# A change to a kernel

A Trainium2 kernel in raw Bass. Each change is traced through the code before it is run; then its result is given, and at the end why.

## The inputs

From the reference program:

~~~python
kernel_name = 'mk_dlrm_tower_d1_rec_r8_bf24d7'
~~~

The reference program's inputs, by name, type and shape:

~~~text
r_dense_features: float32 [512, 128]
ids: int32 [512, 26]
tbl_0: float32 [1000, 128]
tbl_1: float32 [12500, 128]
tbl_2: float32 [1250, 128]
tbl_3: float32 [1250, 128]
tbl_4: float32 [1250, 128]
tbl_5: float32 [1250, 128]
tbl_6: float32 [1000, 128]
tbl_7: float32 [12500, 128]
tbl_8: float32 [1000, 128]
tbl_9: float32 [1250, 128]
tbl_10: float32 [1000, 128]
tbl_11: float32 [1000, 128]
tbl_12: float32 [12500, 128]
tbl_13: float32 [125000, 128]
tbl_14: float32 [12500, 128]
tbl_15: float32 [1000, 128]
tbl_16: float32 [12500, 128]
tbl_17: float32 [1000, 128]
tbl_18: float32 [12500, 128]
tbl_19: float32 [12500, 128]
tbl_20: float32 [1000, 128]
tbl_21: float32 [1000, 128]
tbl_22: float32 [12500, 128]
tbl_23: float32 [1000, 128]
tbl_24: float32 [1000, 128]
tbl_25: float32 [1250, 128]
W_top1: float32 [607, 512]
b_top1: float32 [512]
W_top2: float32 [512, 256]
b_top2: float32 [256]
W_top3: float32 [256, 1]
~~~

## The kernel

This version passes the check below.

~~~python
from contextlib import ExitStack
import concourse.bass as bass
from concourse import mybir
F32 = mybir.dt.float32
F32R = mybir.dt.float32r
I32 = mybir.dt.int32
ALU = mybir.AluOpType
ACT = mybir.ActivationFunctionType
P = 128
QUAD = 32
QUADS = P // QUAD
BLOCKS = 2
SMALL = 6
SLOTS_PER_BANK = 4
WARM_UP = 11
T_BANKS = 2
PICK_CHUNKS = 8
DVE_CHUNKS = 6
MAX_PICKED = 9
def dlrm_tower(nc, dense, ids, pick_ids, pick_tables, tables, w_pairs, w_dense, b1, w2, b2, w3, out):
    B, D = dense.shape
    NG = len(tables)
    NP, V, _ = pick_tables.shape
    NP -= 1
    PV = V // PICK_CHUNKS
    SLOTS = 1 + NG
    NF = SLOTS + NP
    ND = (NF - 1) // 2
    KP, KC, H1 = w_pairs.shape
    FC = NF // KC
    NW = FC + ND - 1
    H2 = w2.shape[1]
    N1, N2 = H1 // P, H2 // P
    NH = N1 // 2
    TILES = B // P
    NQ = -(-SLOTS // SLOTS_PER_BANK)
    RUN = P // QUADS // BLOCKS
    assert D == P and B == 512 and NF % 2 == 1 and NF <= QUAD and KP == FC * ND and RUN * QUAD == 512
    assert V % PICK_CHUNKS == 0 and PV <= P and NP % 2 == 1 and NP >= 5
    assert TILES == 4 and NQ == 5 and N1 % 2 == 0 and N2 == 2
    gram_dram = [[nc.dram_tensor(f"gram_dram{i}_{c}", (FC, NW, P), F32, kind="Internal").ap() for c in range(KC)]
                 for i in range(2)]
    with ExitStack() as ctx:
        def sb(name, shape, dt=F32):
            return ctx.enter_context(nc.sbuf_tensor(name, shape, dt))
        def psum(name, shape):
            return ctx.enter_context(nc.psum_tensor(name, shape, F32))
        def sem(name):
            return ctx.enter_context(nc.semaphore(name))
        table = [sb(f"table{i}", [PV, PICK_CHUNKS, D]) for i in range(2)]
        table_hi = [sb(f"table_hi{i}", [PV, PICK_CHUNKS, D], F32R) for i in range(2)]
        table_lo = [sb(f"table_lo{i}", [PV, PICK_CHUNKS, D], F32R) for i in range(2)]
        wanted = sb("wanted", [PV, NP + 1, B], I32)
        row_number = sb("row_number", [PV, PICK_CHUNKS])
        distance = sb("distance", [PV, PICK_CHUNKS - DVE_CHUNKS, B])
        row_negated = sb("row_negated", [PV, PICK_CHUNKS])
        onehot = [sb(f"onehot{i}", [PV, PICK_CHUNKS, B], F32R) for i in range(2)]
        picked_t = sb("picked_t", [P, NP, B])
        shared_t = sb("shared_t", [P, B // 2])
        ids_sb = sb("ids_sb", [P, TILES, NG], I32)
        rows = [sb(f"rows{i}", [P, SLOTS, D]) for i in range(2)]
        identity = sb("identity", [P, P])
        feat_t = [sb(f"feat_t{i}", [P, P, QUAD]) for i in range(2)]
        dense_t = sb("dense_t", [P, TILES, P])
        gram = [sb(f"gram{i}", [NF, NF, P]) for i in range(2)]
        pairs = [sb(f"pairs{i}", [KP, KC, P]) for i in range(2)]
        w_pairs_sb = sb("w_pairs_sb", [KP, KC, H1])
        w_dense_sb = sb("w_dense_sb", [P, 2, H1])
        w_dense_sum = sb("w_dense_sum", [P, H1])
        w2_sb = sb("w2_sb", [P, N1, H2])
        w3_sb = sb("w3_sb", [P, N2])
        b1_sb = sb("b1_sb", [P, N1])
        b2_sb = sb("b2_sb", [P, N2])
        h1 = [sb(f"h1_{i}", [P, N1, P]) for i in range(2)]
        h2 = [sb(f"h2_{i}", [P, N2, P]) for i in range(2)]
        y_all = sb("y_all", [1, B])
        transposed_ps = [psum(f"transposed_ps{i}", [P, SLOTS_PER_BANK, P]) for i in range(T_BANKS)]
        last_gram_ps = transposed_ps[0][:].rearrange("p n s -> p (n s)")
        gram_ps = [psum(f"gram_ps{k}", [P, 512]) for k in range(BLOCKS)]
        h1_ps = [psum(f"h1_ps{i}", [P, B]) for i in range(2)]
        h2_ps = [psum(f"h2_ps{i}", [P, 2, P]) for i in range(2)]
        picked_ps = h1_ps
        table_loaded = [sem(f"table_loaded{i}") for i in range(2)]
        first_wanted_loaded = [sem(f"first_wanted_loaded{k}") for k in range(2)]
        wanted_loaded = sem("wanted_loaded")
        row_number_made = sem("row_number_made")
        hi_made = sem("hi_made")
        lo_made = sem("lo_made")
        onehot_made_dve = sem("onehot_made_dve")
        row_negated_made = sem("row_negated_made")
        distance_made = sem("distance_made")
        onehot_made_act = sem("onehot_made_act")
        picked = sem("picked")
        picked_copied = sem("picked_copied")
        picked_placed = sem("picked_placed")
        ids_loaded = sem("ids_loaded")
        dense_loaded = [sem(f"dense_loaded{i}") for i in range(2)]
        weights_loaded = sem("weights_loaded")
        identity_zeroed = sem("identity_zeroed")
        identity_made = sem("identity_made")
        gathered = [[sem(f"gathered{i}_{f}") for f in range(NG)] for i in range(2)]
        transposed = sem("transposed")
        evacuated = sem("evacuated")
        pads_zeroed = sem("pads_zeroed")
        weights_summed = sem("weights_summed")
        dense_t_made = sem("dense_t_made")
        gram_done = sem("gram_done")
        gram_copied_act = sem("gram_copied_act")
        gram_copied_dve = sem("gram_copied_dve")
        gram_written = [[sem(f"gram_written{i}_{c}") for c in range(KC)] for i in range(2)]
        pairs_read = [[sem(f"pairs_read{i}_{c}") for c in range(KC)] for i in range(2)]
        layer1_done = [sem(f"layer1_done{half}") for half in range(2)]
        layer2_done = [sem(f"layer2_done{half}") for half in range(2)]
        layer3_done = sem("layer3_done")
        h1_made_act = sem("h1_made_act")
        h1_made_dve = sem("h1_made_dve")
        h2_made_act = sem("h2_made_act")
        h2_made_dve = sem("h2_made_dve")
        y_made = sem("y_made")
        out_written = sem("out_written")
        def wait_after_first(engine, semaphore, count):
            if not isinstance(count, int) or count > 0:
                engine.wait_ge(semaphore, count)
        def gathered_slots(t):
            return SLOTS if t < TILES // 2 else SLOTS - 1
        def quartet(t, q):
            return list(range(SLOTS_PER_BANK * q, min(SLOTS_PER_BANK * (q + 1), gathered_slots(t))))
        def picked_samples(kk, i):
            return slice(B // 2 if isinstance(kk, int) and 2 * kk + i == NP else 0, B)
        def placings(t):
            return t + 2 + max(0, t - TILES // 2 + 1)
        def wait_wanted(engine, kk, i):
            if isinstance(kk, int) and kk == 0:
                engine.wait_ge(first_wanted_loaded[i], 16)
            elif i == 0:
                engine.wait_ge(wanted_loaded, 16 * kk)
        def dve_chunks(kk, i):
            return PICK_CHUNKS if isinstance(kk, int) and kk == 0 and i == 0 else DVE_CHUNKS
        def onehots_of_dve(kk, i, c):
            k = 2 * kk + i
            return c + 1 if isinstance(k, int) and k == 0 else DVE_CHUNKS * k + (PICK_CHUNKS - DVE_CHUNKS) + c + 1
        def blocks(t):
            if t < TILES - 1:
                return [(gram_ps[k], RUN * k, RUN) for k in range(BLOCKS)]
            return [(gram_ps[0], 0, RUN), (gram_ps[1], RUN, RUN - SMALL), (last_gram_ps, QUAD - SMALL, SMALL)]
        def gram_copy(t, k, j):
            bank, first, count = blocks(t)[k]
            source = bank[QUAD * j:QUAD * j + NF, 0:QUAD * count].rearrange("f (r g) -> f g r", g=QUAD)[:, 0:NF, :]
            return gram[t % 2][:, :, QUAD * j + first:QUAD * j + first + count], source
        block = ctx.enter_context(nc.Block())
        N_WEIGHT_DMAS = 6
        @block.sync
        def _(sp):
            def load_table(kk, i):
                k = 2 * kk + i
                wait_after_first(sp, lo_made, k - 1)
                sp.dma_start(table[i][:], pick_tables[bass.ds(k, 1), :, :].rearrange(
                    "o (p c) d -> p (o c) d", c=PICK_CHUNKS)).then_inc(table_loaded[i], 16)
            def load_first_wanted(k):
                sp.dma_start(wanted[:, k, :], pick_ids[k:k + 1, :].to_broadcast([PV, B])).then_inc(first_wanted_loaded[k], 16)
            def load_wanted(kk):
                wait_after_first(sp, wanted_loaded, 16 * (kk - 1))
                sp.dma_start(wanted[:, bass.ds(2 * kk, 2), :], pick_ids[bass.ds(2 * kk, 2), :].unsqueeze(0).to_broadcast(
                    [PV, 2, B])).then_inc(wanted_loaded, 16)
            def load_dense(t):
                if t > 1:
                    sp.wait_ge(transposed, NQ * (t - 2) + 1)
                sp.dma_start(rows[t % 2][:, 0, :], dense[t * P:(t + 1) * P, :]).then_inc(dense_loaded[t % 2], 16)
            def write_gram(t, c):
                i, rows_f, first = t % 2, slice(FC * c, FC * (c + 1)), FC * c + 1
                end = min(first + NW, NF)
                sp.dma_start(gram_dram[i][c][:, 0:end - first, :], gram[i][rows_f, first:end, :]).then_inc(gram_written[i][c], 16)
                if first + NW > NF:
                    sp.dma_start(gram_dram[i][c][:, NF - first:, :], gram[i][rows_f, 0:first + NW - NF, :]).then_inc(
                        gram_written[i][c], 16)
            sp.dma_start(ids_sb[:], ids.rearrange("(t p) f -> p t f", p=P)).then_inc(ids_loaded, 16)
            load_first_wanted(0)
            load_table(0, 0)
            load_table(0, 1)
            load_first_wanted(1)
            load_dense(0)
            load_wanted(1)
            load_dense(1)
            with sp.Fori(1, NP // 2 - 1) as kk:
                load_table(kk, 0)
                load_table(kk, 1)
                load_wanted(kk + 1)
            load_table(NP // 2 - 1, 0)
            load_table(NP // 2 - 1, 1)
            load_wanted(NP // 2)
            load_table(NP // 2, 0)
            load_table(NP // 2, 1)
            sp.dma_start(w_pairs_sb[:], w_pairs).then_inc(weights_loaded, 16)
            sp.dma_start(w_dense_sb[:], w_dense).then_inc(weights_loaded, 16)
            sp.dma_start(w2_sb[:], w2.rearrange("(c p) n -> p c n", p=P)).then_inc(weights_loaded, 16)
            sp.dma_start(w3_sb[:], w3).then_inc(weights_loaded, 16)
            sp.dma_start(b1_sb[:], b1).then_inc(weights_loaded, 16)
            sp.dma_start(b2_sb[:], b2).then_inc(weights_loaded, 16)
            for t in range(TILES):
                i = t % 2
                if t + 2 < TILES:
                    load_dense(t + 2)
                sp.wait_ge(gram_copied_act, BLOCKS * t + len(blocks(t)))
                sp.wait_ge(gram_copied_dve, BLOCKS * t + len(blocks(t)))
                for c in range(KC):
                    write_gram(t, c)
                for c in range(KC):
                    sp.wait_ge(gram_written[i][c], (16 if c == 0 else 32) * (t // 2 + 1))
                    src = bass.AP(tensor=gram_dram[i][c].tensor, offset=gram_dram[i][c].offset,
                                  ap=[[(NW + 1) * P, FC], [P, ND], [1, P]])
                    sp.dma_start(pairs[i][:, c, :], src).then_inc(pairs_read[i][c], 16)
            sp.wait_ge(y_made, TILES)
            sp.dma_start(out, y_all[:]).then_inc(out_written, 16)
            sp.wait_ge(out_written, 16)
        @block.gpsimd
        def _(pool):
            pool.iota(row_number[:], [[1, PICK_CHUNKS]], base=0, channel_multiplier=PICK_CHUNKS,
                      allow_small_or_imprecise_dtypes=True).then_inc(row_number_made, 1)
            pool.memset(identity[:], 0.0).then_inc(identity_zeroed, 1)
            pool.wait_ge(identity_zeroed, 1)
            pool.affine_select(out=identity[:], in_=identity[:], compare_op=ALU.not_equal, fill=1.0, base=0,
                               pattern=[[-1, P]], channel_multiplier=1).then_inc(identity_made, 1)
            pool.wait_ge(ids_loaded, 16)
            for t in range(TILES):
                for f in range(gathered_slots(t) - 1):
                    q = (f + 1) // SLOTS_PER_BANK
                    if t > 1 and (f == 0 or (f + 1) % SLOTS_PER_BANK == 0):
                        pool.wait_ge(transposed, NQ * (t - 2) + q + 1)
                    pool.indirect_dma_start(
                        rows[t % 2][:, f + 1, :], None, tables[f],
                        bass.IndirectOffsetOnAxis(ap=ids_sb[:, t, f:f + 1], axis=0)).then_inc(gathered[t % 2][f], 16)
        @block.tensor
        def _(pe):
            def pick_chunks(kk, i, part, chunks):
                samples = picked_samples(kk, i)
                for c in chunks:
                    last = nc.tensor.matmul(picked_ps[i][:, samples], part[i][:, c, :], onehot[i][:, c, samples],
                                            start=part is table_hi and c == 0,
                                            stop=part is table_lo and c == PICK_CHUNKS - 1)
                return last
            def pick_begin(kk, i):
                k = 2 * kk + i
                wait_after_first(pe, picked_copied, k - 1)
                pe.wait_ge(hi_made, k + 1)
                for c in range(dve_chunks(kk, i)):
                    pe.wait_ge(onehot_made_dve, onehots_of_dve(kk, i, c))
                    pick_chunks(kk, i, table_hi, [c])
            def pick_end(kk, i):
                k = 2 * kk + i
                pe.wait_ge(lo_made, k + 1)
                n = dve_chunks(kk, i)
                last = pick_chunks(kk, i, table_lo, range(n))
                if n < PICK_CHUNKS:
                    pe.wait_ge(onehot_made_act, k)
                    pick_chunks(kk, i, table_hi, range(n, PICK_CHUNKS))
                    last = pick_chunks(kk, i, table_lo, range(n, PICK_CHUNKS))
                last.then_inc(picked, 1)
            def transpose_quartet(t, q):
                m = NQ * t + q
                if m >= T_BANKS:
                    pe.wait_ge(evacuated, m - T_BANKS + 1)
                for n, slot in enumerate(quartet(t, q)):
                    if slot == 0:
                        pe.wait_ge(dense_loaded[t % 2], 16 * (t // 2 + 1))
                    else:
                        pe.wait_ge(gathered[t % 2][slot - 1], 16 * (t // 2 + 1))
                    last = nc.tensor.transpose(transposed_ps[m % T_BANKS][:, n, :], rows[t % 2][:, slot, :], identity[:])
                last.then_inc(transposed, 1)
            def gram_products(t, k):
                if k == 0:
                    pe.wait_ge(evacuated, NQ * (t + 1))
                    pe.wait_ge(picked_placed, placings(t))
                bank, first, count = blocks(t)[k]
                if t > 0 and k < BLOCKS:
                    pe.wait_ge(gram_copied_act, BLOCKS * (t - 1) + k + 1)
                    pe.wait_ge(gram_copied_dve, BLOCKS * (t - 1) + k + 1)
                for r in range(count):
                    for j in range(QUADS):
                        sample = QUAD * j + first + r
                        last = nc.tensor.matmul(
                            bank[QUAD * j:QUAD * (j + 1), r * QUAD:(r + 1) * QUAD],
                            feat_t[t % 2][:, sample, :], feat_t[t % 2][:, sample, :],
                            start=True, stop=True, tile_position=(0, QUAD * j))
                last.then_inc(gram_done, 1)
            def layer1_dense(t):
                if t > 0:
                    pe.wait_ge(h1_made_act, NH * t)
                    pe.wait_ge(h1_made_dve, NH * t)
                pe.wait_ge(dense_t_made, t + 1)
                for n in range(N1):
                    half, m = divmod(n, NH)
                    nc.tensor.matmul(h1_ps[half][:, m * P:(m + 1) * P], w_dense_sum[:, n * P:(n + 1) * P],
                                     dense_t[:, t, :], start=m == 0, stop=False, skip_group_check=True)
            def layer1_pairs(t, chunks=range(KC)):
                for c in chunks:
                    pe.wait_ge(pairs_read[t % 2][c], 16 * (t // 2 + 1))
                    for n in range(N1):
                        half, m = divmod(n, NH)
                        last = nc.tensor.matmul(h1_ps[half][:, m * P:(m + 1) * P], w_pairs_sb[:, c, n * P:(n + 1) * P],
                                                pairs[t % 2][:, c, :], start=False, stop=c == KC - 1, skip_group_check=True)
                        if c == KC - 1 and m == NH - 1:
                            last.then_inc(layer1_done[half], 1)
            def layer2_half(t, m):
                if t > 0:
                    pe.wait_ge(h2_made_dve if m else y_made, t)
                for n in range(N1):
                    if m == 0:
                        half, mm = divmod(n, NH)
                        pe.wait_ge(h1_made_dve if half else h1_made_act, NH * t + mm + 1)
                    last = nc.tensor.matmul(h2_ps[m][:, 0, :], w2_sb[:, n, m * P:(m + 1) * P], h1[t % 2][:, n, :],
                                            start=n == 0, stop=n == N1 - 1)
                last.then_inc(layer2_done[m], 1)
            def layer3(t):
                for m in range(N2):
                    pe.wait_ge(h2_made_dve if m else h2_made_act, t + 1)
                    last = nc.tensor.matmul(h2_ps[0][0:1, 1, :], w3_sb[:, m:m + 1], h2[t % 2][:, m, :],
                                            start=m == 0, stop=m == N2 - 1)
                last.then_inc(layer3_done, 1)
            pe.wait_ge(identity_made, 1)
            for _ in range(WARM_UP):
                nc.tensor.matmul(gram_ps[0][:, 0:P], identity[:], identity[:], start=True, stop=True)
            for i in range(2):
                pick_begin(0, i)
                pick_end(0, i)
            transpose_quartet(0, 0)
            transpose_quartet(0, 1)
            with pe.Fori(1, NP // 2) as kk:
                for i in range(2):
                    pick_begin(kk, i)
                    pick_end(kk, i)
            transpose_quartet(0, 2)
            transpose_quartet(0, 3)
            for i in range(2):
                pick_begin(NP // 2, i)
                pick_end(NP // 2, i)
            transpose_quartet(0, 4)
            transpose_quartet(1, 0)
            transpose_quartet(1, 1)
            pe.wait_ge(pads_zeroed, 2)
            gram_products(0, 0)
            transpose_quartet(1, 2)
            transpose_quartet(1, 3)
            gram_products(0, 1)
            transpose_quartet(1, 4)
            transpose_quartet(2, 0)
            gram_products(1, 0)
            transpose_quartet(2, 1)
            transpose_quartet(2, 2)
            gram_products(1, 1)
            transpose_quartet(2, 3)
            pe.wait_ge(weights_loaded, 16 * N_WEIGHT_DMAS)
            pe.wait_ge(weights_summed, 1)
            layer1_dense(0)
            layer1_pairs(0)
            transpose_quartet(2, 4)
            layer2_half(0, 0)
            layer2_half(0, 1)
            gram_products(2, 0)
            layer3(0)
            transpose_quartet(3, 0)
            transpose_quartet(3, 1)
            gram_products(2, 1)
            layer1_dense(1)
            layer1_pairs(1)
            transpose_quartet(3, 2)
            layer2_half(1, 0)
            layer2_half(1, 1)
            layer1_dense(2)
            layer3(1)
            transpose_quartet(3, 3)
            transpose_quartet(3, 4)
            layer1_pairs(2, [0])
            for k in range(len(blocks(3))):
                gram_products(3, k)
            layer1_pairs(2, range(1, KC))
            layer2_half(2, 0)
            layer2_half(2, 1)
            layer1_dense(3)
            layer3(2)
            layer1_pairs(3)
            layer2_half(3, 0)
            layer2_half(3, 1)
            layer3(3)
        @block.vector
        def _(dve):
            def prepare_pick(kk, i):
                k = 2 * kk + i
                wait_after_first(dve, picked, k - 1)
                wait_wanted(dve, kk, i)
                samples = picked_samples(kk, i)
                for c in range(dve_chunks(kk, i)):
                    dve.tensor_scalar(onehot[i][:, c, samples], wanted[:, bass.ds(k, 1), samples], row_number[:, c:c + 1], None,
                                      ALU.is_equal).then_inc(onehot_made_dve, 1)
                dve.wait_ge(hi_made, k + 1)
                dve.tensor_tensor(table_lo[i][:], table[i][:], table_hi[i][:].bitcast(F32), ALU.subtract).then_inc(lo_made, 1)
            def place_picked(t, first, end):
                dve.tensor_copy(feat_t[t % 2][:, :, SLOTS + first:SLOTS + end].rearrange("d s f -> d f s"),
                                picked_t[:, first:end, t * P:(t + 1) * P]).then_inc(picked_placed, 1)
            def place_shared(t):
                first = (t - TILES // 2) * P
                dve.tensor_copy(feat_t[t % 2][:, :, SLOTS - 1], shared_t[:, first:first + P]).then_inc(picked_placed, 1)
            def free_features(t):
                dve.wait_ge(gram_done, BLOCKS * (t - 1))
                dve.wait_ge(dense_t_made, t - 1)
            def copy_dense(t):
                dve.wait_ge(evacuated, NQ * t + 1)
                dve.tensor_copy(dense_t[:, t, :], feat_t[t % 2][:, :, 0]).then_inc(dense_t_made, 1)
            def evacuate(t, q):
                m, slots = NQ * t + q, quartet(t, q)
                dve.wait_ge(transposed, m + 1)
                dve.tensor_copy(feat_t[t % 2][:, :, slots[0]:slots[-1] + 1].rearrange("d s f -> d f s"),
                                transposed_ps[m % T_BANKS][:, 0:len(slots), :]).then_inc(evacuated, 1)
            def copy_gram(t, k):
                dve.wait_ge(gram_done, BLOCKS * t + k + 1)
                for j in range(QUADS // 2, QUADS):
                    last = dve.tensor_copy(*gram_copy(t, k, j))
                last.then_inc(gram_copied_dve, 1)
            def relu1(t):
                dve.wait_ge(layer1_done[1], t + 1)
                for n in range(NH, N1):
                    dve.tensor_scalar(h1[t % 2][:, n, :], h1_ps[1][:, (n - NH) * P:(n - NH + 1) * P],
                                      b1_sb[:, n:n + 1], 0.0, ALU.add, ALU.max).then_inc(h1_made_dve, 1)
            def relu2(t):
                dve.wait_ge(layer2_done[1], t + 1)
                dve.tensor_scalar(h2[t % 2][:, 1, :], h2_ps[1][:, 0, :], b2_sb[:, 1:2], 0.0,
                                  ALU.add, ALU.max).then_inc(h2_made_dve, 1)
            for i in range(2):
                dve.memset(feat_t[i][:, :, NF:QUAD], 0.0).then_inc(pads_zeroed, 1)
            dve.wait_ge(row_number_made, 1)
            prepare_pick(0, 0)
            prepare_pick(0, 1)
            with dve.Fori(1, NP // 2) as kk:
                prepare_pick(kk, 0)
                prepare_pick(kk, 1)
            evacuate(0, 0)
            evacuate(0, 1)
            copy_dense(0)
            prepare_pick(NP // 2, 0)
            prepare_pick(NP // 2, 1)
            evacuate(0, 2)
            evacuate(0, 3)
            dve.wait_ge(picked_copied, NP - 1)
            place_picked(0, 0, NP - 1)
            evacuate(0, 4)
            dve.wait_ge(picked_copied, NP)
            place_picked(0, NP - 1, NP)
            evacuate(1, 0)
            evacuate(1, 1)
            place_picked(1, 0, NP)
            dve.wait_ge(weights_loaded, 16 * N_WEIGHT_DMAS)
            dve.tensor_tensor(w_dense_sum[:], w_dense_sb[:, 0, :], w_dense_sb[:, 1, :], ALU.add).then_inc(weights_summed, 1)
            copy_gram(0, 0)
            evacuate(1, 2)
            evacuate(1, 3)
            copy_gram(0, 1)
            evacuate(1, 4)
            copy_dense(1)
            free_features(2)
            evacuate(2, 0)
            place_picked(2, 0, NP)
            dve.wait_ge(picked_copied, NP + 1)
            place_shared(2)
            copy_gram(1, 0)
            evacuate(2, 1)
            evacuate(2, 2)
            copy_gram(1, 1)
            evacuate(2, 3)
            relu1(0)
            evacuate(2, 4)
            copy_dense(2)
            relu2(0)
            free_features(3)
            place_picked(3, 0, NP)
            place_shared(3)
            copy_gram(2, 0)
            evacuate(3, 0)
            evacuate(3, 1)
            copy_gram(2, 1)
            relu1(1)
            evacuate(3, 2)
            relu2(1)
            evacuate(3, 3)
            evacuate(3, 4)
            copy_dense(3)
            for k in range(len(blocks(3))):
                copy_gram(3, k)
            relu1(2)
            relu2(2)
            relu1(3)
            relu2(3)
        @block.scalar
        def _(act):
            def high_part(kk, i):
                act.wait_ge(table_loaded[i], 16 * (kk + 1))
                nc.scalar.copy(table_hi[i][:], table[i][:]).then_inc(hi_made, 1)
            def make_onehot(kk, i):
                k = 2 * kk + i
                wait_after_first(act, onehot_made_act, k - 1)
                wait_wanted(act, kk, i)
                samples = picked_samples(kk, i)
                for c in range(DVE_CHUNKS, PICK_CHUNKS):
                    last = nc.scalar.activation(distance[:, c - DVE_CHUNKS, samples], wanted[:, bass.ds(k, 1), samples], ACT.Abs,
                                                bias=row_negated[:, c:c + 1])
                last.then_inc(distance_made, 1)
                act.wait_ge(distance_made, k)
                nc.scalar.activation(onehot[i][:, DVE_CHUNKS:, samples], distance[:, :, samples], ACT.Relu, bias=1.0,
                                     scale=-1.0).then_inc(onehot_made_act, 1)
            def copy_picked(k, i):
                act.wait_ge(picked, k + 1)
                nc.scalar.copy(picked_t[:, bass.ds(k, 1), :], picked_ps[i][:]).then_inc(picked_copied, 1)
            def copy_gram(t, k):
                act.wait_ge(gram_done, BLOCKS * t + k + 1)
                for j in range(QUADS // 2):
                    last = nc.scalar.copy(*gram_copy(t, k, j))
                last.then_inc(gram_copied_act, 1)
            def relu1(t):
                act.wait_ge(layer1_done[0], t + 1)
                for n in range(NH):
                    nc.scalar.activation(h1[t % 2][:, n, :], h1_ps[0][:, n * P:(n + 1) * P], ACT.Relu,
                                         bias=b1_sb[:, n:n + 1]).then_inc(h1_made_act, 1)
            def relu2(t):
                act.wait_ge(layer2_done[0], t + 1)
                nc.scalar.activation(h2[t % 2][:, 0, :], h2_ps[0][:, 0, :], ACT.Relu, bias=b2_sb[:, 0:1]).then_inc(h2_made_act, 1)
            def copy_y(t):
                act.wait_ge(layer3_done, t + 1)
                nc.scalar.copy(y_all[:, t * P:(t + 1) * P], h2_ps[0][0:1, 1, :]).then_inc(y_made, 1)
            act.wait_ge(row_number_made, 1)
            nc.scalar.activation(row_negated[:], row_number[:], ACT.Copy,
                                 scale=-1.0).then_inc(row_negated_made, 1)
            act.wait_ge(row_negated_made, 1)
            high_part(0, 0)
            high_part(0, 1)
            make_onehot(0, 1)
            with act.Fori(0, NP // 2 - 1) as kk:
                for i in range(2):
                    copy_picked(2 * kk + i, i)
                    high_part(kk + 1, i)
                    make_onehot(kk + 1, i)
            copy_picked(NP - 3, 0)
            high_part(NP // 2, 0)
            make_onehot(NP // 2, 0)
            copy_picked(NP - 2, 1)
            high_part(NP // 2, 1)
            make_onehot(NP // 2, 1)
            copy_picked(NP - 1, 0)
            act.wait_ge(picked, NP + 1)
            nc.scalar.copy(shared_t[:], picked_ps[1][:, picked_samples(NP // 2, 1)]).then_inc(picked_copied, 1)
            act.wait_ge(weights_loaded, 16 * N_WEIGHT_DMAS)
            for t in range(2):
                for k in range(BLOCKS):
                    copy_gram(t, k)
            relu1(0)
            relu2(0)
            copy_gram(2, 0)
            copy_y(0)
            copy_gram(2, 1)
            relu1(1)
            relu2(1)
            copy_y(1)
            for k in range(len(blocks(3))):
                copy_gram(3, k)
            relu1(2)
            relu2(2)
            copy_y(2)
            relu1(3)
            relu2(3)
            copy_y(3)
def kernel(**inputs):
    import numpy as np
    import concourse.bacc as bacc
    from concourse.bass_utils import run_bass_kernel_spmd
    ids = np.asarray(inputs["ids"])
    dense = np.ascontiguousarray(inputs["r_dense_features"])
    B, NS = ids.shape
    D = dense.shape[1]
    NF = NS + 1
    ND = (NF - 1) // 2
    KC = 3
    tables = [np.asarray(inputs[f"tbl_{n}"]) for n in range(NS)]
    small = [n for n in range(NS) if tables[n].shape[0] == 1000]
    picked, shared = small[:MAX_PICKED], small[MAX_PICKED]
    gathered = [n for n in range(NS) if n not in picked and n != shared] + [shared]
    feature = np.array([0] + [n + 1 for n in gathered + picked])
    first, second = np.triu_indices(NF, k=1)
    row_of = np.zeros((NF, NF), np.int64)
    row_of[first, second] = row_of[second, first] = D + np.arange(len(first))
    f = np.arange(NF)[:, None]
    order = row_of[feature[f], feature[(f + 1 + np.arange(ND)[None, :]) % NF]].reshape(KC, -1)
    w1 = np.asarray(inputs["W_top1"])
    arrays = {
        "dense": dense,
        "ids": np.ascontiguousarray(ids[:, gathered]),
        "pick_ids": np.ascontiguousarray(ids[:, picked + [shared]].T),
        "pick_tables": np.stack([tables[n] for n in picked + [shared]]),
        "w_pairs": np.ascontiguousarray(w1[order].transpose(1, 0, 2)),
        "w_dense": np.ascontiguousarray(np.stack([w1[:D], w1[D + len(first):]], axis=1)),
        "b1": np.ascontiguousarray(np.asarray(inputs["b_top1"]).reshape(-1, P).T),
        "w2": np.ascontiguousarray(inputs["W_top2"]),
        "b2": np.ascontiguousarray(np.asarray(inputs["b_top2"]).reshape(-1, P).T),
        "w3": np.ascontiguousarray(np.asarray(inputs["W_top3"]).reshape(-1, P).T),
    }
    for n in gathered:
        arrays[f"tbl_{n}"] = np.ascontiguousarray(tables[n])
    nc = bacc.Bacc("TRN2", target_bir_lowering=False, num_devices=1)
    ap = {n: nc.dram_tensor(n, a.shape, mybir.dt.from_np(a.dtype), kind="ExternalInput").ap()
          for n, a in arrays.items()}
    out = nc.dram_tensor("out", (1, B), F32, kind="ExternalOutput").ap()
    dlrm_tower(nc, ap["dense"], ap["ids"], ap["pick_ids"], ap["pick_tables"], [ap[f"tbl_{n}"] for n in gathered],
               ap["w_pairs"], ap["w_dense"], ap["b1"], ap["w2"], ap["b2"], ap["w3"], out)
    result = run_bass_kernel_spmd(nc, [arrays], core_ids=[0])
    return result.results[0]["out"].reshape(B, 1)
~~~

## The check

Each version is built for the chip and then run in the instruction-level simulator with its race detector on. The run must end, and the outputs must be finite and agree with the reference within bounds. A version can fail by a data race, a semaphore race, a deadlock, NaN or inf, wrong values, a read of memory that it has not written, or a refusal by the build. The simulator fills memory that was never written with NaN and refuses most reads of bytes that still belong to an earlier tile.

## Change 1, to the kernel above

~~~diff
--- before.py
+++ after.py
@@ -286,13 +286,15 @@
                 if t > 0:
                     pe.wait_ge(h1_made_act, NH * t)
                     pe.wait_ge(h1_made_dve, NH * t)
+                else:
+                    pe.wait_ge(picked_copied, NP + 1)
                 pe.wait_ge(dense_t_made, t + 1)
                 for n in range(N1):
                     half, m = divmod(n, NH)
                     nc.tensor.matmul(h1_ps[half][:, m * P:(m + 1) * P], w_dense_sum[:, n * P:(n + 1) * P],
                                      dense_t[:, t, :], start=m == 0, stop=False, skip_group_check=True)
-            def layer1_pairs(t, chunks=range(KC)):
-                for c in chunks:
+            def layer1_pairs(t):
+                for c in range(KC):
                     pe.wait_ge(pairs_read[t % 2][c], 16 * (t // 2 + 1))
                     for n in range(N1):
                         half, m = divmod(n, NH)
@@ -343,14 +345,14 @@
             gram_products(0, 1)
             transpose_quartet(1, 4)
             transpose_quartet(2, 0)
+            pe.wait_ge(weights_loaded, 16 * N_WEIGHT_DMAS)
+            pe.wait_ge(weights_summed, 1)
+            layer1_dense(0)
             gram_products(1, 0)
             transpose_quartet(2, 1)
             transpose_quartet(2, 2)
             gram_products(1, 1)
             transpose_quartet(2, 3)
-            pe.wait_ge(weights_loaded, 16 * N_WEIGHT_DMAS)
-            pe.wait_ge(weights_summed, 1)
-            layer1_dense(0)
             layer1_pairs(0)
             transpose_quartet(2, 4)
             layer2_half(0, 0)
@@ -365,14 +367,13 @@
             transpose_quartet(3, 2)
             layer2_half(1, 0)
             layer2_half(1, 1)
-            layer1_dense(2)
-            layer3(1)
             transpose_quartet(3, 3)
             transpose_quartet(3, 4)
-            layer1_pairs(2, [0])
+            layer1_dense(2)
             for k in range(len(blocks(3))):
                 gram_products(3, k)
-            layer1_pairs(2, range(1, KC))
+            layer3(1)
+            layer1_pairs(2)
             layer2_half(2, 0)
             layer2_half(2, 1)
             layer1_dense(3)
@@ -556,9 +557,9 @@
             copy_gram(2, 1)
             relu1(1)
             relu2(1)
-            copy_y(1)
             for k in range(len(blocks(3))):
                 copy_gram(3, k)
+            copy_y(1)
             relu1(2)
             relu2(2)
             copy_y(2)
~~~

### Trace

1. Hunks in order.
 - `layer1_dense`: for t = 0 adds `pe.wait_ge(picked_copied, NP + 1)`. It touches `picked_copied` and `h1_ps`, which is `picked_ps`.
 - `layer1_pairs`: loses its `chunks` argument and always runs `range(KC)`.
 - `layer1_dense(0)` and its two weight waits move ahead of `gram_products(1, 0)`; `layer1_pairs(0)` stays.
 - `layer1_dense(2)` moves after `transpose_quartet(3, 4)`; `layer3(1)` moves after the three `gram_products(3, k)`; `layer1_pairs(2)` runs whole, after `layer3(1)`.
 - ACT: `copy_y(1)` moves after the three `copy_gram(3, k)`.

2. Can `picked_copied` reach NP + 1? The ACT loop runs kk = 0 to NP//2 − 2, giving NP − 3 copies. Then come `copy_picked` of NP − 3, NP − 2 and NP − 1, which makes NP, and the `shared_t` copy adds one. The total is exactly NP + 1. ACT is the only incrementer and is strict FIFO per the Trainium skill's PSUM page. The copies wait on `picked`, whose matmuls precede on PE, so the wait is reachable.

3. Does `layer1_dense(0)` now overwrite `h1_ps` before the picks are read? The old position came after `transpose_quartet(2, 3)`, m = 13, which waits `evacuated` 12. That is `evacuate(2, 1)`, which follows the DVE wait `picked_copied, NP + 1`. The move loses this indirect order, since `transpose_quartet(2, 0)`, m = 10, waits only for 9. The added `else` wait restores it: both banks' ACT reads are finished, the `shared_t` read included.

4. Are its operands ready? `weights_loaded` and `weights_summed` moved with it. `dense_t_made` 1 comes from `copy_dense(0)`, early on DVE.
 Could the earlier wait form a cycle? DVE increments `weights_summed` after `place_picked(1, 0, NP)`, before `copy_gram(0, 0)`. That needs only transposes through (1, 1), already issued. PE's earlier `transpose_quartet(1, 4)`, m = 9, already needs `evacuated` 8, which is `evacuate(1, 2)`, later than `weights_summed` on DVE. SP issues the weight DMAs before its t loop, after waits on `lo_made` alone. No cycle.

5. Does the open group in `h1_ps` survive `gram_products(1, *)` and the transposes? Those write `gram_ps` and `transposed_ps`, separate 2 KiB tensors of 512 fp32. The PSUM page says `first_mm` clears bits only in the bank containing its output. Within each h1 bank `start=m == 0` is set once; later columns find clear bits and overwrite, then `layer1_pairs(0)` adds. The sum is intact.

6. `layer1_dense(2)`, later: it waits `h1_made_act` and `h1_made_dve` at 2·NH (`relu1(1)`) and `dense_t_made` 3 (`copy_dense(2)`). DVE does both before `evacuate(3, 2)`. The transposes now ahead of it, m = 18 and 19, wait `evacuated` 17 and 18; DVE reaches 18 after `relu1(1)`, whose `layer1_pairs(1)` is already issued. This settles too.

7. `gram_products(3, k)`: k = 0 waits `evacuated` 20 and `placings(3)` = 7. PE has issued every transpose, so DVE gets there; its `relu2(1)` needs only `layer2_half(1, 1)`, issued earlier. The third block uses `transposed_ps[0]`, last evacuated for m = 18, covered by 20. Gram copies of t = 2, counts 5 and 6, precede on ACT and DVE.

8. Does any reuse depend on the removed `layer1_pairs(2, [0])`? `copy_gram(3)` rewrites `gram[1]`, whose t = 1 DMA reads finished before `pairs_read[1][c]` reached 16, waited by `layer1_pairs(1)` ahead of these grams. The same chain protects `gram_dram[1]` and `pairs[1]`. `pairs[0]` has no later writer after t = 2. Nothing depended on it.

9. `layer3(1)` and `copy_y(1)`: PE order is grams 3, `layer3(1)`, `layer1_pairs(2)`, `layer2_half(2, 0)`; ACT order is `copy_gram(3, *)`, `copy_y(1)`, `relu1(2)`. Grams need nothing from `copy_y(1)`; `copy_y(1)` gets `layer3_done` 2; `layer2_half(2, 0)` waits `y_made` 2 before rewriting `h2_ps[0]`. In `layer3(1)` the `h2_made_act` and `h2_made_dve` waits at 2 cover the reads of `h2[1]` and the earlier readers of `h2_ps`. `h2[1]` is next written by `relu2(3)`, after later PE work. With the old ACT order `copy_y(1)` would have blocked grams; both sides moved consistently.

10. Remaining: `layer1_pairs(2)` sees `pairs_read[0][c]` 32; SP issues that after gram copies of t = 2 and never waits on t = 2 pairs. Stop and `layer1_done` on the last chunk are unchanged. No fault was found; the riskiest access is the early write of `h1_ps` over the picks, closed by `pe.wait_ge(picked_copied, NP + 1)`. The forecast is a pass.

Verdict before the run: it passes the check (chance of passing: 95 in 100).

### Result

The version passed the check.

## Why change 1 passed

A near version failed with a data race:

~~~text
PsumBankConflict: PSUM bank conflict (core 0): PE WRITE(h1_ps1) and the earlier Activation READ(h1_ps1) both use PSUM bank 5, partitions 0-31, and nothing orders them: the earlier instruction is Activation instruction #48 and engine PE is only synchronized with Activation instructions through #47.
Prior Instruction I-1761 : ACT TensorCopy wait:S[picked]>=10 out=[dt.float32@shared_t_set:[[256, 128], [1, 256]]] in=[dt.float32@h1_ps1_set+256:[[512, 128], [1, 256]]]  update:S[picked_copied]++1
[cut]
~~~

From that version to this one:

~~~diff
--- before.py
+++ after.py
@@ -287,4 +287,6 @@
                     pe.wait_ge(h1_made_act, NH * t)
                     pe.wait_ge(h1_made_dve, NH * t)
+                else:
+                    pe.wait_ge(picked_copied, NP + 1)
                 pe.wait_ge(dense_t_made, t + 1)
                 for n in range(N1):
~~~

The riskiest place is the new position of `layer1_dense(0)`. Its first matmuls write `h1_ps`, which is `picked_ps`, while ACT may still be copying `picked_ps[1]` into `shared_t`. The added `pe.wait_ge(picked_copied, NP + 1)` waits for that copy, which is the last of NP + 1 increments.

The near version lacks exactly that `else` branch. Its message names PE writing `h1_ps1` against the ACT copy that waits `picked` >= 10 and writes `shared_t`; PE is ordered only through ACT instruction #47, one short. The code agrees. In the moved position `transpose_quartet(2, 0)` waits `evacuated` 9, and DVE before that had waited only `picked_copied` NP.

In the original kernel `layer1_dense(0)` followed `transpose_quartet(2, 3)`, which waits `evacuated` 12. That count is `evacuate(2, 1)`, placed after `dve.wait_ge(picked_copied, NP + 1)`, so the order held indirectly.

The rule comes from the message and from the Trainium skill's PSUM page: a TensorE write and a ScalarE read may not share a bank and quadrant at once, and the hardware does not arbitrate.

The trace in hindsight. The forecast was right. Step 3 decided it: it found the lost indirect order, which the near version's message confirms, and the line that restores it, which the pass confirms.

False words, none affecting the result:
- Step 4, "after waits on `lo_made` alone": `load_wanted` also waits on `wanted_loaded`.
- Step 4, "needs only transposes through (1, 1)": DVE also waits on `picked_copied` NP and `weights_loaded`.
- Step 6, "DVE does both": `h1_made_act` comes from ACT.
- Step 9, "`copy_y(1)` would have blocked grams": of the gram copies, `gram_products(3, k)` waits only for those of t = 2, so the old order would only delay ACT's t = 3 copies.

The pass settles the deadlock doubts of steps 4, 7 and 9 for the simulator.

To carry over. When a matmul that reuses a PSUM bank is moved earlier, find which later wait had ordered it after the bank's last reader on another engine, and check that a wait that covers that reader, directly or indirectly, still comes before the matmul.
